# A change to a kernel

A Trainium2 kernel in raw Bass. Each change is traced through the code before it is run; then its result is given, and at the end why.

## The inputs

From the reference program:

~~~python
kernel_name = 'mk_decoder_preln_d2_seqx_r4_ca5b38'
~~~

The reference program's inputs, by name, type and shape:

~~~text
x: float32 [8, 112, 512]
ctx_2048: float32 [8, 375, 512]
mask_Bx1xSxS_fk0: float32 [8, 1, 112, 112]
mask_BxS2_bk0: bool [8, 375]
L0_attn_Wq: float32 [512, 32, 64]
L0_attn_bq: float32 [32, 64]
L0_attn_Wk: float32 [512, 8, 64]
L0_attn_bk: float32 [8, 64]
L0_attn_Wv: float32 [512, 8, 64]
L0_attn_bv: float32 [8, 64]
L0_attn_Wo: float32 [32, 64, 512]
L0_attn_bo: float32 [512]
L0_attn_sinks: float32 [32]
L0_xattn_Wq: float32 [512, 512]
L0_xattn_Wk: float32 [512, 512]
L0_xattn_Wv: float32 [512, 512]
L0_xattn_Wo: float32 [512, 512]
L0_xattn_gate: float32 [1, 32, 1, 1]
L0_ffn_router_logits: float32 [512, 8]
L0_ffn_gating_einsum: float32 [8, 2, 512, 512]
L0_ffn_linear: float32 [8, 512, 512]
L0_ffn_per_expert_scale: float32 [8]
L0_ffn_router_scale: float32 [512]
L1_attn_Wq: float32 [2048, 512]
L1_attn_Wk_down: float32 [64, 512]
L1_attn_Wk_up: float32 [512, 64]
L1_attn_Wv_down: float32 [96, 512]
L1_attn_Wv_up: float32 [512, 96]
L1_attn_k_anchor: float32 [512]
L1_attn_v_anchor: float32 [512]
L1_attn_Wo: float32 [512, 2048]
L1_ffn_amp_w: float32 [512, 512]
L1_ffn_amp_b: float32 [512]
L1_ffn_ph_w: float32 [512, 512]
L1_ffn_ph_b: float32 [512]
L1_ffn_ent_w: float32 [2, 512, 2048]
L1_ffn_ent_b: float32 [2, 2048]
L1_ffn_ent_pw: float32 [2, 2048, 512]
L1_ffn_ent_pb: float32 [2, 512]
L1_ffn_path_w: float32 [2, 2, 512, 512]
L1_ffn_path_b: float32 [2, 2, 512]
L1_ffn_phase: float32 [2, 2, 512]
L1_ffn_ln3_g: float32 [2, 512]
L1_ffn_ln3_b: float32 [2, 512]
L1_ffn_ln4_g: float32 [2, 512]
L1_ffn_ln4_b: float32 [2, 512]
~~~

## The kernel

This version passes the check below. Parts that the changes do not touch are left out, as marked.

~~~python
from contextlib import ExitStack
import numpy as np
import concourse.bass as bass
from concourse import mybir
F32 = mybir.dt.float32
U8 = mybir.dt.uint8
ALU = mybir.AluOpType
ACT = mybir.ActivationFunctionType
AX = mybir.AxisListType
NBATCH = 8
S = 112
D = 512
SC = 375
KC = 125
UB = 2
NU = NBATCH // UB
UT = UB * S
# ... lines 18 to 32 left out
    def activation(self, o, i, f, **k):
        return self.of(size(i))
    def memset(self, o, v):
        return self.of(size(o))
    def tensor_copy(self, o, i):
        return self.of(size(o))
    def tensor_reduce(self, o, i, *_, **k):
        return self.of(size(i))
    def tensor_scalar(self, o, i, *_, **k):
        return self.of(size(i))
    def tensor_tensor(self, o, i, j, *_, **k):
        return self.of(size(o))
    def scalar_tensor_tensor(self, o, i, s, j, *_, **k):
        return self.of(size(o))
    def reciprocal(self, o, i):
        return self.of(size(i))
    def bn_stats(self, o, i):
        return self.of(size(i))
    def bn_aggr(self, o, i):
        return self.of(size(i))
# ... lines 53 to 59 left out
        self.queue, self.issue, self.after = queue, issue, after
# ... lines 61 to 63 left out
class Queue:
    def __init__(self, name, sem):
        self.name, self.sem, self.ops = name, sem, []
# ... lines 67 to 74 left out
class Load:
    def __init__(self, queue, sem, issues, after, mb=0.0):
# ... lines 77 to 101 left out
def count(queues):
# ... lines 103 to 106 left out
    for q in queues:
        n = 0
        for op in q.ops:
            if op.sem is q.sem and op.used:
                n += 1
                op.value = n
def play(engine, queue):
    seen = {}
    for op in queue.ops:
# ... lines 116 to 125 left out
        if op.sem is not queue.sem:
# ... lines 127 to 133 left out
        at = sum(p.shape[1] for p in parts)
# ... lines 135 to 156 left out
    c1, s1 = np.cos(ang), np.sin(ang)
# ... lines 158 to 175 left out
NCST = CONSTS.shape[1]
COLS = {"bq": (0, 16), "bk": (16, 4), "rscale": (20, 4), "kanch": (24, 4), "wr": (28, 32), "entb": (60, 32)}
NCOL = 92
ROWS = {"bv": (0, 512), "bo": (512, 512), "sinks": (1024, 32), "gate": (1056, 32), "pes": (1088, 8),
# ... lines 180 to 183 left out
WSLOTS = 10
LEAD = 8000
# ... lines 186 to 190 left out
def program(nc, a, out, stop=9):
    with ExitStack() as ctx:
        def sb(name, shape, dt=F32):
            return ctx.enter_context(nc.sbuf_tensor(name, shape, dt))
        def sem(name):
            return ctx.enter_context(nc.semaphore(name))
        PS = ctx.enter_context(nc.psum_tensor("PS", [128, 8, 512], F32))
        x = sb("x", [128, NBATCH, D])
        xT = sb("xT", [128, 4, NBATCH * S])
        W = sb("W", [128, WSLOTS, 2048])
        R = sb("R", [128, RSIZE])
        cst = sb("cst", [128, NCST])
        col = sb("col", [128, NCOL])
        row = sb("row", [128, NROW])
        st = sb("st", [128, NBATCH, 6])
        mv = sb("mv", [128, NBATCH, 2])
# ... lines 207 to 212 stand in the diff
        act = Queue("act", sem("s_act"))
# ... lines 214 to 216 left out
        def load(name, pairs, *after, q=sp):
            return Load(q, sem("d_" + name), [
                (lambda e, d=d, s=s: e.dma_start(d, s)) for d, s in pairs], after,
                sum(d.shape[0] * size(d) * 4e-6 for d, s in pairs))
        def last():
            return [q.ops[-1] for q in (pe, dve, act, pool) if q.ops]
        def C(name, lo=0, hi=128):
            at, n = CST[name]
            return cst[lo:hi, at:at + n]
        def CL(name):
            at, n = COLS[name]
            return col[:, at:at + n]
        def RW(name, hi=S):
# ... lines 230 to 232 left out
        def mm(o, l, r, start, stop_, *after):
            work[0] += 4 * size(o)
            return pe(lambda e: e.matmul(o, l, r, start=start, stop=stop_), *after)
# ... lines 236 to 238 left out
        free = [None] * 8
        def pick(banks):
            return min(banks, key=lambda n: when(free[n]))
        LOADS[0] = 0.0
# ... lines 243 to 248 stand in the diff
        read_x = [None] * NBATCH
        ncount = [0]
        def norm(b, deps, src=None, dst=None):
            src = x[0:S, b, :] if src is None else src
            k = ncount[0] % 2
            ncount[0] += 1
            dst_, w = (xn[0:S, k, :], xn_free[k]) if dst is None else (dst, None)
            o1 = dve(lambda e: e.bn_stats(st[0:S, b, :], src), deps)
            o2 = dve(lambda e: e.bn_aggr(mv[0:S, b, :], st[0:S, b, :]), o1)
            o3 = dve(lambda e: e.tensor_scalar(veps[0:S, b:b + 1], mv[0:S, b, 1:2], 1e-5, None, ALU.add), o2)
            o4 = pool(lambda e: e.tensor_tensor(rstd[0:S, b:b + 1], veps[0:S, b:b + 1], mhalf[0:S, 0:1],
                                                ALU.pow), o3, c_mh)
# ... lines 261 to 282 stand in the diff
        xT_free = [None] * NBATCH
        x_ready = [l_x[b // UB] for b in range(NBATCH)]
        def wload(name, slot, src, n, *after):
            return load(name, [(W[:, slot:slot + n, :], src)], *after)
# ... lines 287 to 293 left out
        at = [0]
        def carve(n):
            o = at[0]
            at[0] += n
            assert at[0] <= RSIZE, at[0]
            return R[:, o:o + n]
# ... lines 300 to 303 left out
        SS = carve(2 * 1792).rearrange("p (z n) -> p z n", z=2)
# ... lines 305 to 309 left out
        any0 = [4, 5, 6, 7]
# ... lines 311 to 316 left out
        def rope(bank, ba, bb, cos, sin, da, db, w_out, mmop):
            T4 = t4_buf[0]
            A = PS[:, bank, 0:UT].rearrange("p (b n) -> p b n", b=UB)
# ... lines 320 to 491 left out
        def weave(main, fill, share, lead=LEAD, anyb=(4, 5, 6, 7)):
# ... lines 493 to 517 left out
        def chain(*gens):
            for g in gens:
                yield from g
        def prep(u, banks, extra=None):
            got = []
            for i in range(UB):
                b = u * UB + i
                o5, k, v = norm(b, [x_ready[b]])
                read_x[b] = o5
                if extra:
                    extra(b)
                got.append((b, v, o5, k))
            for b, v, o5, k in got:
                yield [o5]
                put_t(b, v, [o5], pick(banks), k)
            yield [xT_ready[b]]
# ... lines 534 to 536 left out
        for _ in chain(prep(0, any0, add_bo), prep(1, any0, add_bo), project0(0, list(range(8)))):
            pass
        for u in range(NU):
            fill = []
            if u + 2 < NU:
# ... lines 542 to 547 stand in the diff
            last_q0 = [done for done in xT_free]
            l_xw = [wload(f"wx{n}", n, a["wx"][:, n:n + 1, :], 1, last_q0) for n in range(4)]
# ... lines 550 to 560 left out
            SX = carve(2 * 896).rearrange("p (z n) -> p z n", z=2)
# ... lines 562 to 572 left out
            t128 = sb("t128", [128, 128])
            Wx = [W[:, n, :].rearrange("p (k n) -> p k n", k=4) for n in range(4)]
# ... lines 575 to 581 stand in the diff
            qx_free = [None, None]
# ... lines 583 to 677 left out
            def attendx(b):
# ... lines 679 to 691 left out
                def scores(n):
# ... lines 693 to 717 left out
                    else:
# ... lines 719 to 735 left out
                        if par == 1:
# ... lines 737 to 745 stand in the diff
                        got = []
                        for half in range(2):
                            bank = pick(anyx)
                            slot = px_n[0] % 8
                            px_n[0] += 1
                            for h in range(4):
                                e_ = half * 4 + h
                                t = tr(PS[0:S, bank, h * S:(h + 1) * S], SX[0:S, zz, e_ * S:(e_ + 1) * S], S,
                                       o5, free[bank])
                            oe = evac(half, PX[0:S, slot, :], PS[0:S, bank, 0:448], t, px_free[slot])
# ... lines 756 to 770 stand in the diff
                    got = []
                    for t_ in range(3):
                        bank = pick(anyx)
                        slot = px_n[0] % 8
# ... lines 775 to 780 left out
                        free[bank] = oe
# ... lines 782 to 788 stand in the diff
                            oe, slot = got[t_]
# ... lines 790 to 812 left out
                    d6 = dve(lambda e: e.tensor_tensor(OX[0:S, c * 128:(c + 1) * 128],
                                                       OX[0:S, c * 128:(c + 1) * 128], t128[0:S, :], ALU.add),
                             d5, d3)
# ... lines 816 to 829 stand in the diff
                    t = tr(PS[:, bank, c * S:(c + 1) * S], OX[0:S, c * 128:(c + 1) * 128], S, state["o"], free[bank])
# ... lines 831 to 841 left out
                free[bk2] = xa
# ... lines 843 to 850 stand in the diff
                    fills.append(context(b + 1))
# ... lines 852 to 861 stand in the diff
            rt = sb("rt", [128, 12, 64])
# ... lines 863 to 881 stand in the diff
                ssq.append(o)
# ... lines 883 to 930 left out
            cw = dve(lambda e: e.tensor_tensor(r8(11), r8(7), RW("pes").unsqueeze(1).to_broadcast([S, 8, 8]),
                                               ALU.mult), d)
# ... lines 933 to 938 stand in the diff
            for e_ in range(8):
                Wg = W[:, 3 * (e_ % 2):3 * (e_ % 2) + 2, :].rearrange("p a (k n) -> p (a k) n", k=2)
                Wl = W[:, 3 * (e_ % 2) + 2, :].rearrange("p (k n) -> p k n", k=4)
                for h in range(2):
# ... lines 943 to 945 left out
                    for c in range(4):
# ... lines 947 to 957 left out
                        o2 = dve(lambda e, bu=bu, zs=zs, z=z, c=c: e.tensor_tensor(
                            GA[:, z, c, :], GS[:, zs, :], PS[:, bu, 0:448], ALU.mult), o1, o, ga_free[z], f_dve)
# ... lines 960 to 965 stand in the diff
                        for k in range(4):
# ... lines 967 to 969 left out
                        oa = dve(lambda e, bank=bank, b=b, sc=sc: e.scalar_tensor_tensor(
                            x[0:S, b, :], PS[0:S, bank, :], sc, x[0:S, b, :], ALU.mult, ALU.add), o, cw, accd[b])
# ... lines 972 to 982 stand in the diff
            LQ = carve(2 * 16 * UT).rearrange("p (z c a n) -> p z c a n", z=2, c=8, a=2)
# ... lines 984 to 988 left out
            LS = carve(2 * 896).rearrange("p (z n) -> p z n", z=2)
# ... lines 990 to 1008 stand in the diff
            lt_free = [None]
            def projectl(u):
# ... lines 1011 to 1042 left out
                yield
                for c in range(8):
# ... lines 1045 to 1051 stand in the diff
                    yield
                l_done[u] = (kr, vr, qr)
# ... lines 1054 to 1059 stand in the diff
            def attendl(u):
                z = u % 2
                kr, vr, qr = l_done[u]
                todo = [(i, g) for i in range(UB) for g in range(2)]
                state = {}
                def scores(n):
# ... lines 1066 to 1068 left out
                    for j in range(4):
                        for ab in range(2):
                            for r in range(2):
                                ro = slice(64 * r, 64 * r + 64)
                                o = mm(PS[0:S, 2 * zz + r, j * S:(j + 1) * S], LQ[ro, z, 4 * g + j, ab, tk],
# ... lines 1074 to 1080 stand in the diff
                        PS[0:S, 2 * zz:2 * zz + 2, 0:448].rearrange("p r (j n) -> p r j n", j=4),
                        C("causal", 0, S).unsqueeze(1).unsqueeze(1).to_broadcast([S, 2, 4, S]), ALU.add),
                        o, lss_free[zz], f_dve)
# ... lines 1084 to 1102 stand in the diff
                        bank = pick(anyl)
                        slot = lp_n[0] % 4
                        lp_n[0] += 1
                        for j in range(4):
                            h = 4 * r + j
                            t = tr(PS[0:S, bank, j * S:(j + 1) * S], LS[0:S, zz, h * S:(h + 1) * S], S, o4, free[bank])
# ... lines 1109 to 1114 stand in the diff
                        yield oe
# ... lines 1116 to 1121 left out
                        d3 = dve(lambda e, r=r, bank=bank: e.tensor_tensor(
                            LO[0:S, r * 512:(r + 1) * 512].rearrange("p (h n) -> p h n", h=4),
                            PS[0:S, bank, :].rearrange("p (h n) -> p h n", h=4),
                            sm[:, 2, 4 * r:4 * r + 4].unsqueeze(2).to_broadcast([S, 4, 128]), ALU.mult),
# ... lines 1126 to 1132 stand in the diff
                        yield dd[half]
# ... lines 1134 to 1142 left out
                    lo_free[0] = t
# ... lines 1144 to 1150 stand in the diff
                             o, x_ready[b])
# ... lines 1152 to 1181 stand in the diff
            scale5 = float(np.float32(1.0) / np.sqrt(np.float32(512)))
            any5 = [5, 6, 7]
            c5_free = [None] * 2
            l_c5 = [None] * 8
# ... lines 1186 to 1214 stand in the diff
                    bank = pick(any5)
# ... lines 1216 to 1219 left out
                    sv = S5[0:S, z, :]
# ... lines 1221 to 1227 stand in the diff
                                                   accum_out=s5[0:S, b, 2:3]), o)
# ... lines 1229 to 1257 left out
                for b in range(NBATCH + 1):
                    if b < NBATCH:
# ... lines 1260 to 1270 stand in the diff
                            yield l_ent[l, j]
                        for m in range(4):
                            o = mm(PS[:, m, :], wT[:, m * 128:(m + 1) * 128], pw, k == 0, k == 15, l_ent[l, j],
# ... lines 1274 to 1280 stand in the diff
                        elif kk == 3:
# ... lines 1282 to 1289 left out
                    free[4] = oe
# ... lines 1291 to 1304 stand in the diff
            else:
                weave(readout(), products(), SHARE5)
        if stop >= 6:
# ... lines 1308 to 1310 left out
            H = carve(NBATCH * D).rearrange("p (b n) -> p b n", b=NBATCH)
# ... lines 1312 to 1343 stand in the diff
                        o = mm(PS[0:S, bank, :], xT[:, k, b * S:(b + 1) * S], w[:, k, :], k == 0, k == 3,
                               xT_ready[b], l_ap, free[bank])
# ... lines 1346 to 1380 stand in the diff
                p1 = W[:, 5 + l, :].rearrange("p (k n) -> p k n", k=4)
                m0 = rb(f"ph{l}0", 128).unsqueeze(1).to_broadcast([128, 4, D])
                m1_ = rb(f"ph{l}1", 128).unsqueeze(1).to_broadcast([128, 4, D])
                d0 = dve(lambda e: e.tensor_tensor(p0, p0, m0, ALU.mult), mod, l_pw[l])
                q0 = dve(lambda e: e.tensor_tensor(p1, p1, m1_, ALU.mult), mod, l_pw[l])
                wp = dve(lambda e: e.tensor_tensor(p0, p0, p1, ALU.add), d0, q0)
                d0 = pool(lambda e: e.tensor_tensor(rb(f"pb{l}0"), rb(f"pb{l}0"), rb(f"ph{l}0"), ALU.mult), mod, l_rb)
# ... lines 1388 to 1401 stand in the diff
                r1 = pool(lambda e: e.tensor_tensor(y, hb, rb(bias), ALU.add), hr[b], y_free[z], wd)
                bank = b % 4
                for k in range(4):
                    o = mm(PS[0:S, bank, :], xT[:, k, b * S:(b + 1) * S], w[:, k, :], k == 0, k == 3,
                           xT_ready[b], wd, free[bank])
                xT_free[b] = o
                r2 = dve(lambda e: e.tensor_tensor(y, PS[0:S, bank, :], y, ALU.add), o, r1)
                free[bank] = r2
                o1 = dve(lambda e: e.bn_stats(st[0:S, b, :], y), r2)
                o2 = dve(lambda e: e.bn_aggr(mv[0:S, b, :], st[0:S, b, :]), o1)
                o3 = dve(lambda e: e.tensor_scalar(veps[0:S, b:b + 1], mv[0:S, b, 1:2], 1e-5, None, ALU.add), o2)
                o4 = pool(lambda e: e.tensor_tensor(rstd[0:S, b:b + 1], veps[0:S, b:b + 1], mhalf[0:S, 0:1],
                                                    ALU.pow), o3, c_mh)
                return l, part, b, z, o4
            def finish(l, part, b, z, o4):
                hb = H[0:S, b, :]
                y = TS[0:S, z, :]
                gn, bn = (f"g3{l}", f"b3{l}") if part == 0 else (f"g4{l}", f"b4{l}")
                o5 = dve(lambda e: e.tensor_scalar(y, y, mv[0:S, b, 0:1], rstd[0:S, b:b + 1], ALU.subtract,
                                                   ALU.mult), o4)
                r3 = dve(lambda e: e.tensor_tensor(y, y, rb(gn), ALU.mult), o5, l_rb)
                r4 = pool(lambda e: e.tensor_tensor(hb, y, rb(bn), ALU.add), r3, xT_ready[b])
                y_free[z] = r4
                hr[b] = r4
# ... lines 1426 to 1443 stand in the diff
        count(queues)
        block = ctx.enter_context(nc.Block())
        @block.sync
        def _(e):
            play(e, sp)
            for s_ in stores:
                e.wait_ge(s_.sem, s_.value)
# ... lines 1451 to 1481 left out
    ln = i["L0_ffn_linear"].reshape(8, 4, 128, 512).transpose(0, 2, 1, 3)
# ... lines 1483 to 1528 left out
~~~

## The check

Each version is built for the chip and then run in the instruction-level simulator with its race detector on. The run must end, and the outputs must be finite and agree with the reference within bounds. A version can fail by a data race, a semaphore race, a deadlock, NaN or inf, wrong values, a read of memory that it has not written, or a refusal by the build. The simulator fills memory that was never written with NaN and refuses most reads of bytes that still belong to an earlier tile.

## Change 1, to the kernel above

~~~diff
--- before.py
+++ after.py
@@ -207,6 +207,7 @@
         rstd = sb("rstd", [128, NBATCH])
         veps = sb("veps", [128, NBATCH])
         mhalf = sb("mhalf", [128, 16])
+        pad = sb("pad", [128, 4])
         xn = sb("xn", [128, 2, D])
         pe = Queue("pe", sem("s_pe"))
         dve = Queue("dve", sem("s_dve"))
@@ -243,6 +244,7 @@
         l_c = load("cst", [(cst[:, :], a["consts"]), (col[:, :], a["cols"]), (row[:, :], a["rows"])])
         l_x = [load(f"x{u}", [(x[0:S, u * UB:(u + 1) * UB, :], a["x"][:, u * UB:(u + 1) * UB, :])])
                for u in range(NU)]
+        c_pad = pool(lambda e: e.memset(pad[:, :], 0.0))
         c_mh = pool(lambda e: e.memset(mhalf[:, :], -0.5))
         xn_free = [None, None]
         xT_ready = [None] * NBATCH
@@ -261,22 +263,25 @@
             o5 = dve(lambda e: e.tensor_scalar(dst_, src, mv[0:S, b, 0:1], rstd[0:S, b:b + 1],
                                                ALU.subtract, ALU.mult), o4, w)
             return o5, k, dst_
-        def norm_t(b, deps, bank, src=None):
-            o5, k, v = norm(b, deps, src)
-            read_x[b] = o5
-            return put_t(b, v, [o5], bank, k)
-        def put_t(b, v, deps, bank, k=None, eng=None):
+        def stats(b, deps):
+            o1 = dve(lambda e: e.bn_stats(st[0:S, b, :], x[0:S, b, :]), deps)
+            o2 = dve(lambda e: e.bn_aggr(mv[0:S, b, :], st[0:S, b, :]), o1)
+            return dve(lambda e: e.tensor_scalar(veps[0:S, b:b + 1], mv[0:S, b, 1:2], 1e-5, None, ALU.add), o2)
+        def scaled(b, deps):
+            k = ncount[0] % 2
+            ncount[0] += 1
+            v = xn[0:S, k, :]
+            o5 = dve(lambda e: e.tensor_scalar(v, x[0:S, b, :], mv[0:S, b, 0:1], rstd[0:S, b:b + 1],
+                                               ALU.subtract, ALU.mult), deps, xn_free[k])
+            return o5, k, v
+        def put_t(b, v, deps, bank, k=None):
             for c in range(4):
                 t = tr(PS[:, bank, c * S:(c + 1) * S], v[:, c * 128:(c + 1) * 128], S, deps, free[bank], l_c)
             if k is not None:
                 xn_free[k] = t
-            e_ = act if eng is None else eng
             src_ = PS[:, bank, 0:4 * S].rearrange("p (c n) -> p c n", c=4)
             dst_ = xT[:, :, b * S:(b + 1) * S]
-            if e_ is act:
-                o = act(lambda e: e.activation(dst_, src_, ACT.Copy), t, xT_free[b])
-            else:
-                o = dve(lambda e: e.tensor_copy(dst_, src_), t, xT_free[b])
+            o = act(lambda e: e.activation(dst_, src_, ACT.Copy), t, xT_free[b])
             free[bank] = o
             xT_ready[b] = o
             return o
@@ -542,6 +547,8 @@
                 fill.append(prep(u + 2, any0, add_bo))
             if u + 1 < NU:
                 fill.append(project0(u + 1, any0))
+            elif stop >= 2:
+                fill.append(prep(0, any0))
             weave(attend0(u), chain(*fill), SHARE0)
         if stop >= 2:
             fence = last()
@@ -575,7 +582,7 @@
             l_mk = load("mask", [(MK[0:S], a["mask"])], fence)
             o_tg = act(lambda e: e.activation(tg[:, :], RW("gate", 128), ACT.Tanh), fence)
             ones_x = pool(lambda e: e.memset(VX[0:S, :, :, :, 16:17], 1.0), fence)
-            f_dve = dve(lambda e: e.tensor_copy(veps[0:1, 0:1], veps[0:1, 0:1]), fence)
+            f_dve = dve(lambda e: e.tensor_copy(pad[0:1, 0:1], pad[0:1, 2:3]), fence, c_pad)
             l_ct = [None] * NBATCH
             ct_free = [None, None]
             kc_free = [None, None]
@@ -737,9 +744,8 @@
                             qm_free[c % 2] = o
                             masks(c + 2)
                         state[n] = ops
-                def values(n):
+                def turned(n):
                     c, kind = tasks[n]
-                    pvb = 6 + c % 2
                     if kind == 0:
                         zz = c % 2
                         o5 = state[n]
@@ -756,15 +762,7 @@
                             free[bank] = oe
                             got.append((oe, slot))
                         sx_free[zz] = t
-                        for half in range(2):
-                            oe, slot = got[half]
-                            yield oe
-                            for h in range(4):
-                                ln = 4 * half + h
-                                o = mm(PS[0:S, pvb, ln * 17:ln * 17 + 17], PX[0:S, slot, h * S:(h + 1) * S],
-                                       VX[0:S, z, i, 8 * c + ln, :], True, True, oe, ones_x, free[pvb])
-                            px_free[slot] = o
-                        return
+                        return got
                     par = kind - 1
                     zz = (c * 2 + par) % 2
                     ops = state[n]
@@ -782,7 +780,24 @@
                         got.append((oe, slot))
                         yield
                     p_free[zz] = t
-                    yield oe
+                    return got
+                def values(n):
+                    c, kind = tasks[n]
+                    pvb = 6 + c % 2
+                    got = turn[n]
+                    if kind == 0:
+                        for half in range(2):
+                            oe, slot = got[half]
+                            yield oe
+                            for h in range(4):
+                                ln = 4 * half + h
+                                o = mm(PS[0:S, pvb, ln * 17:ln * 17 + 17], PX[0:S, slot, h * S:(h + 1) * S],
+                                       VX[0:S, z, i, 8 * c + ln, :], True, True, oe, ones_x, free[pvb])
+                            px_free[slot] = o
+                        return
+                    par = kind - 1
+                    ops = state[n]
+                    yield got[2][0]
                     for r in range(4):
                         ln = 2 * r + par
                         for t_ in range(3):
@@ -816,14 +831,17 @@
                     state["o"] = d6
                 masks(0)
                 masks(1)
-                for n in range(len(tasks) + 1):
+                turn = {}
+                for n in range(len(tasks) + 2):
                     if n < len(tasks):
                         if tasks[n][1] == 0:
                             yield qm_done[tasks[n][0] % 2]
                         yield from scores(n)
-                    if n >= 1:
+                    if 1 <= n <= len(tasks):
                         yield state[n - 1]
-                        yield from values(n - 1)
+                        turn[n - 1] = yield from turned(n - 1)
+                    if n >= 2:
+                        yield from values(n - 2)
                 yield state["o"]
                 bank = pick(anyx)
                 for c in range(4):
@@ -843,8 +861,8 @@
                 x_ready[b] = xa
                 kc_free[zc] = px_free[(px_n[0] - 1) % 8]
                 qx_free[z] = px_free[(px_n[0] - 1) % 8]
-            for _ in chain(prep(0, anyx), projectx(0), context(0)):
-                pass
+            weave(projectx(0), context(0), 1.5)
+            moe_stats = []
             for b in range(NBATCH):
                 fills = []
                 if b + 1 < NBATCH:
@@ -852,10 +870,12 @@
                 if b % UB == 0 and b // UB + 1 < NU:
                     fills += [prep(b // UB + 1, anyx), projectx(b // UB + 1)]
                 weave(attendx(b), chain(*fills), SHAREX if len(fills) > 1 else 0.5 * SHAREX)
+                if b == NBATCH - 2:
+                    l_e0 = wload("we0", 0, a["we"][0], 3, pe.ops[-1])
+                moe_stats.append(stats(b, x_ready[b]))
         if stop >= 3:
             fence = last()
             at[0] = 0
-            ACC = carve(NBATCH * D).rearrange("p (b n) -> p b n", b=NBATCH)
             GA = carve(2 * 4 * 448).rearrange("p (z c n) -> p z c n", z=2, c=4)
             GS = carve(2 * 448).rearrange("p (z n) -> p z n", z=2)
             sq = carve(D)
@@ -863,19 +883,25 @@
             wr2 = sb("wr2", [128, 4, 8])
             ss8 = sb("ss8", [128, 8])
             f_act = act(lambda e: e.activation(sq[0:1, 0:1], cst[0:1, 0:1], ACT.Copy), fence)
-            f_dve = dve(lambda e: e.tensor_copy(veps[0:1, 0:1], veps[0:1, 0:1]), fence)
+            f_dve = dve(lambda e: e.tensor_copy(pad[0:1, 0:1], pad[0:1, 2:3]), fence, c_pad)
             l_we = [None] * 8
             def load_e(x_, *after):
                 l_we[x_] = wload(f"we{x_}", 3 * (x_ % 2), a["we"][x_], 3, *after)
-            load_e(0, fence)
+            l_we[0] = l_e0
             load_e(1, fence)
+            o4 = pool(lambda e: e.tensor_tensor(rstd[0:S, 0:8], veps[0:S, 0:8], mhalf[0:S, 0:8], ALU.pow),
+                      moe_stats, c_mh, fence)
+            normed = {0: scaled(0, [o4, x_ready])}
             wr_o = [dve(lambda e, k=k: e.tensor_scalar(
                 wr2[:, k, :], CL("wr")[:, 8 * k:8 * k + 8], CL("rscale")[:, k:k + 1], None, ALU.mult))
                 for k in range(4)][-1]
             ssq = []
             for b in range(NBATCH):
-                norm_t(b, [x_ready[b], fence], 4 + b % 2)
-                k = (ncount[0] - 1) % 2
+                if b + 1 < NBATCH:
+                    normed[b + 1] = scaled(b + 1, o4)
+                o5, k, v = normed[b]
+                read_x[b] = o5
+                put_t(b, v, [o5], (b + 2) % 8, k)
                 o = act(lambda e, b=b, k=k: e.activation(sq[0:S, :], xn[0:S, k, :], ACT.Square,
                                                          accum_out=ss8[0:S, b:b + 1]), read_x[b], f_act, ssq[-1:])
                 xn_free[k] = [xn_free[k], o]
@@ -933,6 +959,16 @@
             gs_free, ga_free = [None, None], [None, None]
             accd = list(x_ready)
             nb = [0]
+            LQS, LOS = [6, 7, 8, 2], [0, 9, 3, 4]
+            l_lq, l_lo = [None] * 4, [None] * 4
+            def load_l(n, *after):
+                l_lq[n] = wload(f"w1q{n}", LQS[n], a["w1q"][:, n:n + 1, :], 1, *after)
+            def load_lo(n, *after):
+                l_lo[n] = wload(f"w1o{n}", LOS[n], a["w1o"][:, n:n + 1, :], 1, *after)
+            if stop >= 4:
+                for n in range(3):
+                    load_l(n, fence)
+                load_lo(1, fence)
             def nbank():
                 nb[0] += 1
                 return nb[0] % 8
@@ -960,6 +996,9 @@
                         free[bu] = o2
                         gs_free[zs] = o2
                         ga.append(o2)
+                    if e_ == 7:
+                        for n in range(4):
+                            xT_free[4 * h + n] = o
                     for i in range(4):
                         b = h * 4 + i
                         bank = nbank()
@@ -972,11 +1011,18 @@
                         free[bank] = oa
                         accd[b] = oa
                     ga_free[z] = o
+                    if e_ == 7:
+                        for n in range(4):
+                            x_ready[4 * h + n] = accd[4 * h + n]
+                    if (e_, h) == (7, 0) and stop >= 4:
+                        l_prep = prep(0, list(range(8)))
+                        next(l_prep)
                 if e_ + 2 < 8:
                     load_e(e_ + 2, o)
-            for b in range(NBATCH):
-                x_ready[b] = accd[b]
-                xT_free[b] = o
+                if e_ == 6 and stop >= 4:
+                    load_l(3, o)
+                    l_ls = load("w1s", [(W[:, 1, 0:1664], a["w1s"])], o)
+                    load_lo(0, o)
         if stop >= 4:
             fence = last()
             at[0] = 0
@@ -990,19 +1036,18 @@
             LP = carve(4 * 448).rearrange("p (z n) -> p z n", z=4)
             LO = carve(1024)
             LOT = carve(8 * S).rearrange("p (t n) -> p t n", t=8)
-            ls = sb("ls", [128, 2, 3, 8])
-            l_lq = [wload(f"w1q{n}", n, a["w1q"][:, n:n + 1, :], 1, fence) for n in range(4)]
-            l_ls = load("w1s", [(W[:, 8, 0:1664], a["w1s"])], fence)
-            l_lo = wload("w1o", 4, a["w1o"], 4, fence)
+            ls = sb("ls", [128, 3, 3, 8])
+            load_lo(2, fence)
+            load_lo(3, fence)
             f_act = act(lambda e: e.activation(LT[0:1, 0, 0:1], cst[0:1, 0:1], ACT.Copy), fence)
-            f_dve = dve(lambda e: e.tensor_copy(veps[0:1, 0:1], veps[0:1, 0:1]), fence)
-            f_pool = pool(lambda e: e.memset(veps[0:1, 1:2], 0.0), fence)
-            Wlq = W[:, 0:4, :].rearrange("p a (c k n) -> p (a c) k n", c=2, k=4)
-            Wlo = W[:, 4:8, :].rearrange("p a (t n) -> p (a t) n", n=D)
-            kd_w = W[:, 8, 0:256].rearrange("p (k n) -> p k n", k=4)
-            vd_w = W[:, 8, 256:640].rearrange("p (k n) -> p k n", k=4)
-            ku_w = W[0:64, 8, 640:1152]
-            vu_w = W[0:96, 8, 1152:1664]
+            f_dve = dve(lambda e: e.tensor_copy(pad[0:1, 0:1], pad[0:1, 2:3]), fence, c_pad)
+            f_pool = pool(lambda e: e.memset(pad[0:1, 1:2], 0.0), fence)
+            Wlq = [W[:, n, :].rearrange("p (c k n) -> p c k n", c=2, k=4) for n in LQS]
+            Wlo = [W[:, n, :].rearrange("p (t n) -> p t n", n=D) for n in LOS]
+            kd_w = W[:, 1, 0:256].rearrange("p (k n) -> p k n", k=4)
+            vd_w = W[:, 1, 256:640].rearrange("p (k n) -> p k n", k=4)
+            ku_w = W[0:64, 1, 640:1152]
+            vu_w = W[0:96, 1, 1152:1664]
             l_free = [None, None]
             anyl = [4, 5, 6, 7]
             l_done = [None] * NU
@@ -1045,7 +1090,7 @@
                     bank = pick(anyl)
                     for ab in range(2):
                         for k in range(4):
-                            o = mm(PS[:, bank, ab * UT:(ab + 1) * UT], Wlq[:, c, k, ab * 128:ab * 128 + 128],
+                            o = mm(PS[:, bank, ab * UT:(ab + 1) * UT], Wlq[c // 2][:, c % 2, k, ab * 128:ab * 128 + 128],
                                    xT[:, k, tok], k == 0, k == 3, xr, l_lq[c // 2], free[bank])
                     qr[c] = rope(bank, 0.0, 0.0, C("l1cos"), C("l1sin"), LQ[:, z, c, 0, :], LQ[:, z, c, 1, :],
                                  [l_free[z], f_pool], o)
@@ -1054,6 +1099,7 @@
                 for i in range(UB):
                     xT_free[u * UB + i] = o
             lss_free, lp_free = [None, None], [None] * 4
+            sm_free = [None] * 3
             lo_free, lot_free = [None], [None]
             lp_n = [0]
             scale1 = float(np.float32(1.0) / np.sqrt(np.float32(128)))
@@ -1074,7 +1120,7 @@
                                        LK[ro, z, g, ab, tk], ab == 0, ab == 1, qr[4 * g + j], kr[g],
                                        free[2 * zz + r])
                         yield
-                    sm = ls[0:S, zz]
+                    sm = ls[0:S, n % 3]
                     v3 = LS[0:S, zz, :].rearrange("p (h n) -> p h n", h=8)
                     o1 = dve(lambda e: e.tensor_tensor(
                         LS[0:S, zz, :].rearrange("p (r j n) -> p r j n", r=2, j=4),
@@ -1084,19 +1130,17 @@
                     for r in range(2):
                         free[2 * zz + r] = o1
                     o2 = dve(lambda e: e.tensor_reduce(sm[:, 0, :], v3, AX.X, ALU.max, negate=True), o1,
-                             lss_free[zz])
+                             sm_free[n % 3])
                     o3 = dve(lambda e: e.tensor_scalar(sm[:, 1, :], sm[:, 0, :], scale1, None, ALU.mult), o2)
                     for h in range(8):
                         o4 = act(lambda e, h=h: e.activation(
                             v3[:, h, :], v3[:, h, :], ACT.Exp, bias=sm[:, 1, h:h + 1], scale=scale1,
                             accum_out=sm[:, 2, h:h + 1]), o3, f_act)
                     state[n] = o4
-                def values(n):
-                    i, g = todo[n]
-                    b = u * UB + i
+                def turned(n):
                     zz = n % 2
                     o4 = state[n]
-                    sm = ls[0:S, zz]
+                    sm = ls[0:S, n % 3]
                     rc = dve(lambda e: e.reciprocal(sm[:, 2, :], sm[:, 2, :]), o4)
                     got = []
                     for r in range(2):
@@ -1109,6 +1153,13 @@
                         oe = evac(r, LP[0:S, slot, :], PS[0:S, bank, 0:448], t, lp_free[slot])
                         free[bank] = oe
                         got.append((oe, slot))
+                    lss_free[zz] = t
+                    return got, rc
+                def values(n):
+                    i, g = todo[n]
+                    b = u * UB + i
+                    got, rc = turn[n]
+                    sm = ls[0:S, n % 3]
                     dd = []
                     for r in range(2):
                         oe, slot = got[r]
@@ -1126,7 +1177,7 @@
                             o, rc, lo_free[0])
                         free[bank] = d3
                         dd.append(d3)
-                    lss_free[zz] = [t, d3]
+                    sm_free[n % 3] = d3
                     lastpv = o
                     oes = []
                     for half in range(2):
@@ -1144,7 +1195,7 @@
                     yield oes
                     bo_ = pick(anyl)
                     for c in range(8):
-                        o = mm(PS[0:S, bo_, :], LOT[:, c, :], Wlo[:, g * 8 + c, :], c == 0, c == 7, oes, l_lo,
+                        o = mm(PS[0:S, bo_, :], LOT[:, c, :], Wlo[2 * g + c // 4][:, c % 4, :], c == 0, c == 7, oes, l_lo,
                                free[bo_])
                     lot_free[0] = o
                     xa = dve(lambda e: e.tensor_tensor(x[0:S, b, :], x[0:S, b, :], PS[0:S, bo_, :], ALU.add),
@@ -1152,30 +1203,42 @@
                     free[bo_] = xa
                     x_ready[b] = xa
                     return lastpv
-                for n in range(5):
+                turn = {}
+                for n in range(6):
                     if n < 4:
                         yield [free[2 * (n % 2)], free[2 * (n % 2) + 1]]
                         yield from scores(n)
-                    if n >= 1:
+                    if 1 <= n <= 4:
                         yield state[n - 1]
-                        lp = yield from values(n - 1)
+                        turn[n - 1] = turned(n - 1)
+                    if n >= 2:
+                        lp = yield from values(n - 2)
                 l_free[z] = lp
-            for _ in chain(prep(0, anyl), projectl(0)):
+            for _ in chain(l_prep, projectl(0)):
                 pass
+            l_ent = {}
+            def load_ent(l, j, *after):
+                l_ent[l, j] = load(f"ent{l}{j}", [(W[:, j, :], a["entwT"][l][:, j, :]),
+                                                  (W[:, 4 + j, :], a["entpw"][l][:, j, :])], *after)
             for u in range(NU):
                 fill = chain(prep(u + 1, anyl), projectl(u + 1)) if u + 1 < NU else iter(())
                 weave(attendl(u), fill, SHAREL)
+                if u == NU - 2 and stop >= 5:
+                    load_ent(0, 1, pe.ops[-1])
+                    load_ent(0, 2, pe.ops[-1])
         if stop >= 5:
             fence = last()
             at[0] = 0
             C5 = carve(2 * 1500).rearrange("p (z k n) -> p z k n", z=2, k=4)
             M5 = carve(2 * 1536).rearrange("p (z t n) -> p z t n", z=2, t=3)
             MF = carve(3000).rearrange("p (b n) -> p b n", b=8)
-            NB = carve(3000).rearrange("p (b n) -> p b n", b=8)
+            NB = carve(2 * SC).rearrange("p (z n) -> p z n", z=2)
+            T5 = carve(2 * D).rearrange("p (k n) -> p k n", k=2)
             S5 = carve(2 * SC).rearrange("p (z n) -> p z n", z=2)
             P5 = carve(2 * 3 * S).rearrange("p (z t n) -> p z t n", z=2, t=3)
             mu = carve(8 * SC // 4).bitcast(U8)
-            keep = at[0]
+            keep = max(at[0], 13312)
+            at[0] = keep
             BC = carve(2 * D).rearrange("p (k n) -> p k n", k=2)
             RA = carve(6 * D).rearrange("p (k n) -> p k n", k=6)
             s5 = sb("s5", [128, 8, 4])
@@ -1186,29 +1249,44 @@
             def load5(b):
                 l_c5[b] = load(f"c5{b}", [(C5[:, b % 2], a["ctxT"][b]), (M5[0:KC, b % 2], a["ctx"][b])],
                                fence, c5_free[b % 2])
-            l_ent = {}
-            def load_ent(l, j, *after):
-                l_ent[l, j] = load(f"ent{l}{j}", [(W[:, j, :], a["entwT"][l][:, j, :]),
-                                                  (W[:, 4 + j, :], a["entpw"][l][:, j, :])], *after)
             l_mu = load("mu", [(mu[0:S, :], a["cmask"])], fence)
             load5(0)
             load_ent(0, 0, fence)
-            load_ent(0, 1, fence)
             load5(1)
-            load_ent(0, 2, fence)
             load_ent(0, 3, fence)
             l_ra = load("rows2a", [(RA, a["rows2"][:, 0:6, :])], fence)
             m1 = dve(lambda e: e.tensor_copy(MF[0:S, :, :], mu[0:S, :].rearrange("p (b n) -> p b n", b=8)),
                      l_mu, fence)
-            m2 = dve(lambda e: e.tensor_scalar(NB[0:S, :, :], MF[0:S, :, :], -1.0, 1e30, ALU.add, ALU.mult), m1)
             m3 = dve(lambda e: e.tensor_reduce(s5[0:S, :, 3], MF[0:S, :, :], AX.X, ALU.max), m1)
             s5_free = [None, None]
             p5_free = [None, None]
+            def cos_sin(v, s_, c_, scale, ops, w=None):
+                hi = v.shape[0]
+                o1 = act(lambda e: e.activation(s_, v, ACT.Sin, scale=scale / 2), ops, w, fence)
+                o2 = act(lambda e: e.activation(c_, v, ACT.Abs), ops, w, fence)
+                o3 = act(lambda e: e.activation(c_, c_, ACT.Sin, bias=C("halfpi", 0, hi), scale=-scale / 2), o2)
+                o4 = dve(lambda e: e.tensor_tensor(c_, c_, s_, ALU.subtract), o3, o1)
+                o5 = dve(lambda e: e.tensor_tensor(c_, c_, s_, ALU.mult), o4)
+                return dve(lambda e: e.tensor_scalar(v, c_, 2.0, 1.0, ALU.mult, ALU.add), o5)
+            mod = []
             def readout():
                 pend = {}
+                def modes():
+                    for n in range(4):
+                        ph = RA[:, 2 + n, :]
+                        u = T5[:, 0, :]
+                        d = dve(lambda e, ph=ph: e.tensor_scalar(u, ph, float(1 / (2 * np.pi)), 12582912.0, ALU.mult,
+                                                                 ALU.add), l_ra, mod[-1:])
+                        d = dve(lambda e: e.tensor_scalar(u, u, -12582912.0, None, ALU.add), d)
+                        d = dve(lambda e, ph=ph: e.scalar_tensor_tensor(ph, u, -6.28125, ph, ALU.mult, ALU.add), d)
+                        d = dve(lambda e, ph=ph: e.scalar_tensor_tensor(
+                            ph, u, -float(2 * np.pi - 6.28125), ph, ALU.mult, ALU.add), d)
+                        mod.append(cos_sin(ph, u, T5[:, 1, :], 1.0, d))
                 def scores5(b):
                     z = b % 2
                     o5, k, v = norm(b, [x_ready[b]])
+                    m2 = dve(lambda e: e.tensor_scalar(NB[0:S, z, :], MF[0:S, b, :], -1.0, 1e30, ALU.add, ALU.mult),
+                             m1)
                     yield o5
                     put_t(b, v, [o5], pick(any5), k)
                     yield [xT_ready[b], l_c5[b]]
@@ -1221,7 +1299,7 @@
                     o = dve(lambda e: e.tensor_tensor(sv, PS[0:S, bank, 0:SC], MF[0:S, b, :], ALU.mult), o, m2,
                             s5_free[z])
                     free[bank] = o
-                    o = dve(lambda e: e.tensor_tensor(sv, sv, NB[0:S, b, :], ALU.add), o)
+                    o = dve(lambda e: e.tensor_tensor(sv, sv, NB[0:S, z, :], ALU.add), o)
                     o = dve(lambda e: e.tensor_reduce(s5[0:S, b, 0:1], sv, AX.X, ALU.max, negate=True), o)
                     o = dve(lambda e: e.tensor_scalar(s5[0:S, b, 1:2], s5[0:S, b, 0:1], scale5, None, ALU.mult), o)
                     o = act(lambda e: e.activation(sv, sv, ACT.Exp, bias=s5[0:S, b, 1:2], scale=scale5,
@@ -1260,11 +1338,13 @@
                         yield from scores5(b)
                     if b >= 1:
                         yield from values5(b - 1)
+                    if b == 6:
+                        modes()
             wc_done = [None, None]
             def products():
                 for l in range(2):
                     for k in range(16):
-                        j, kk = divmod(k, 4)
+                        j, kk = (1, 2, 0, 3)[k // 4], k % 4
                         wT = W[:, j, kk * D:(kk + 1) * D]
                         pw = W[:, 4 + j, kk * D:(kk + 1) * D]
                         if kk == 0:
@@ -1274,7 +1354,7 @@
                                    free[m], fence)
                             if m % 2:
                                 yield
-                        eb = CL("entb")[:, 16 * l + k:16 * l + k + 1].to_broadcast([128, S])
+                        eb = CL("entb")[:, 16 * l + 4 * j + kk:16 * l + 4 * j + kk + 1].to_broadcast([128, S])
                         o = mm(PS[0:S, 4, :], eb, pw, k == 0, k == 15, free[4])
                         if kk == 3 and l == 0:
                             load_ent(1, j, o)
@@ -1291,14 +1371,13 @@
                     got.append(oe)
                     wc_done[l] = got
                     yield
-            l_rest = []
+            l_rest = {}
             def load_rest(j, *after):
                 if j == 0:
-                    l_rest.append(load("ampph", [(W[:, 0, :], a["ampph"][:, 0, :]), (W[:, 4, :], a["ampph"][:, 1, :])],
-                                       *after))
+                    l_rest[0] = load("ampph", [(W[:, 0, :], a["ampph"][:, 0, :]), (W[:, 4, :], a["ampph"][:, 1, :])], *after)
                 elif j < 3:
-                    l_rest.append(load(f"path{j}", [(W[:, j, :], a["pathw"][j - 1][:, 0, :]),
-                                                    (W[:, 4 + j, :], a["pathw"][j - 1][:, 1, :])], *after))
+                    l_rest[j] = load(f"path{j}", [(W[:, j, :], a["pathw"][j - 1][:, 0, :]),
+                                                  (W[:, 4 + j, :], a["pathw"][j - 1][:, 1, :])], *after)
             if stop == 5:
                 for _ in readout():
                     pass
@@ -1312,32 +1391,28 @@
             TS = carve(4 * D).rearrange("p (k n) -> p k n", k=4)
             assert at[0] <= keep
             f_act = act(lambda e: e.activation(TS[0:1, 0, 0:1], cst[0:1, 0:1], ACT.Copy), fence)
-            f_dve = dve(lambda e: e.tensor_copy(veps[0:1, 0:1], veps[0:1, 0:1]), fence)
-            f_pool = pool(lambda e: e.memset(veps[0:1, 1:2], 0.0), fence)
+            f_dve = dve(lambda e: e.tensor_copy(pad[0:1, 0:1], pad[0:1, 2:3]), fence, c_pad)
+            f_pool = pool(lambda e: e.memset(pad[0:1, 1:2], 0.0), fence)
             l_rb = load("rows2b", [(RB, a["rows2"][:, 6:20, :])], fence)
-            l_ap, *l_pw = l_rest
+            l_ap, l_pw = l_rest[0], [l_rest[1], l_rest[2]]
             def rb(name, hi=S):
                 n = ROW2.index(name)
                 return RA[0:hi, n, :] if n < 6 else RB[0:hi, n - 6, :]
             def amp(b):
                 return W[0:S, 3 + 4 * (b // 4), (b % 4) * D:(b % 4 + 1) * D]
-            def cos_sin(v, s_, c_, scale, ops, w=None):
-                hi = v.shape[0]
-                o1 = act(lambda e: e.activation(s_, v, ACT.Sin, scale=scale / 2), ops, w, f_act)
-                o2 = act(lambda e: e.activation(c_, v, ACT.Abs), ops, w, f_act)
-                o3 = act(lambda e: e.activation(c_, c_, ACT.Sin, bias=C("halfpi", 0, hi), scale=-scale / 2), o2)
-                o4 = dve(lambda e: e.tensor_tensor(c_, c_, s_, ALU.subtract), o3, o1)
-                o5 = dve(lambda e: e.tensor_tensor(c_, c_, s_, ALU.mult), o4)
-                return dve(lambda e: e.tensor_scalar(v, c_, 2.0, 1.0, ALU.mult, ALU.add), o5)
+            def entering(b):
+                put_t(b, normed[b][2], [normed[b][0]], 4 + b % 2, normed[b][1])
             hr = [None] * NBATCH
+            pre = [None] * NBATCH
+            y_free = [None] * 4
             Wa = W[:, 0, :].rearrange("p (k n) -> p k n", k=4)
             Wp_ = W[:, 4, :].rearrange("p (k n) -> p k n", k=4)
-            normed = {0: norm(0, [x_ready[0]])}
-            for b in range(NBATCH):
+            normed = {0: norm(0, [x_ready[0]]), 1: norm(1, [x_ready[1]])}
+            def amp_phase(b):
                 if b + 1 < NBATCH:
-                    normed[b + 1] = norm(b + 1, [x_ready[b + 1]])
-                o5, k, v = normed[b]
-                put_t(b, v, [o5], 4 + b % 2, k)
+                    entering(b + 1)
+                if b + 2 < NBATCH:
+                    normed[b + 2] = norm(b + 2, [x_ready[b + 2]])
                 got = []
                 for bank, w in ((2 * (b % 2), Wa), (2 * (b % 2) + 1, Wp_)):
                     for k in range(4):
@@ -1346,35 +1421,28 @@
                     got.append((o, bank))
                 xT_free[b] = o
                 (oa, ba), (op, bp) = got
-                d1 = dve(lambda e, b=b, ba=ba: e.tensor_tensor(amp(b), PS[0:S, ba, :], rb("ampb"), ALU.add),
+                d1 = dve(lambda e: e.tensor_tensor(amp(b), PS[0:S, ba, :], rb("ampb"), ALU.add),
                          oa, l_ra, fence)
                 free[ba] = d1
-                d2 = dve(lambda e, b=b, bp=bp: e.tensor_tensor(H[0:S, b, :], PS[0:S, bp, :], rb("phb"), ALU.add), op)
+                d2 = dve(lambda e: e.tensor_tensor(H[0:S, b, :], PS[0:S, bp, :], rb("phb"), ALU.add), op)
                 free[bp] = d2
-                a1 = act(lambda e, b=b: e.activation(amp(b), amp(b), ACT.Sigmoid), d1)
-                a2 = act(lambda e, b=b: e.activation(H[0:S, b, :], H[0:S, b, :], ACT.Tanh), d2)
+                pre[b] = (d1, d2)
+            def bounded(b):
+                a1 = act(lambda e: e.activation(amp(b), amp(b), ACT.Sigmoid), pre[b][0])
+                a2 = act(lambda e: e.activation(H[0:S, b, :], H[0:S, b, :], ACT.Tanh), pre[b][1])
                 hr[b] = [a1, a2]
             cs_free = [None, None]
-            for b in range(NBATCH):
+            def wave(b):
                 z = b % 2
-                a3 = cos_sin(H[0:S, b, :], TS[0:S, 2 * z, :], TS[0:S, 2 * z + 1, :], float(np.pi), hr[b], cs_free[z])
+                if b == 4:
+                    y_free[:] = [list(cs_free)] * 4
+                    cs_free[:] = [xT_free[7], xT_free[7]]
+                room = TS if b < 4 else W[:, 0, :].rearrange("p (k n) -> p k n", k=4)
+                a3 = cos_sin(H[0:S, b, :], room[0:S, 2 * z, :], room[0:S, 2 * z + 1, :], float(np.pi), hr[b],
+                             cs_free[z])
                 cs_free[z] = a3
-                hr[b] = pool(lambda e, b=b: e.tensor_tensor(H[0:S, b, :], H[0:S, b, :], amp(b), ALU.mult),
+                hr[b] = pool(lambda e: e.tensor_tensor(H[0:S, b, :], H[0:S, b, :], amp(b), ALU.mult),
                              a3, hr[b])
-            for l in range(2):
-                bcomb = pool(lambda e, l=l: e.tensor_tensor(rb(f"entpb{l}"), BC[0:S, l, :], rb(f"entpb{l}"), ALU.add),
-                             wc_done[l], l_rb)
-            PH = RA[:, 2:6, :]
-            G4 = W[:, 3, :].rearrange("p (k n) -> p k n", k=4)
-            G4b = W[:, 7, :].rearrange("p (k n) -> p k n", k=4)
-            magic = 12582912.0
-            c1 = 6.28125
-            c2 = float(2 * np.pi - 6.28125)
-            d = dve(lambda e: e.tensor_scalar(G4, PH, float(1 / (2 * np.pi)), magic, ALU.mult, ALU.add), l_ra, hr)
-            d = dve(lambda e: e.tensor_scalar(G4, G4, -magic, None, ALU.add), d)
-            d = dve(lambda e: e.scalar_tensor_tensor(PH, G4, -c1, PH, ALU.mult, ALU.add), d)
-            d = dve(lambda e: e.scalar_tensor_tensor(PH, G4, -c2, PH, ALU.mult, ALU.add), d)
-            mod = cos_sin(PH, G4, G4b, 1.0, d)
             wp_done = []
             def paths(l):
                 p0 = W[:, 1 + l, :].rearrange("p (k n) -> p k n", k=4)
@@ -1388,14 +1456,25 @@
                 d1 = pool(lambda e: e.tensor_tensor(rb(f"pb{l}1"), rb(f"pb{l}1"), rb(f"ph{l}1"), ALU.mult), mod)
                 d2 = pool(lambda e: e.tensor_tensor(rb(f"pb{l}0"), rb(f"pb{l}0"), rb(f"pb{l}1"), ALU.add), d0, d1)
                 wp_done.append([wp, d2])
-            y_free = [cs_free] * 4
+            entering(0)
+            for b in range(4):
+                amp_phase(b)
+                bounded(b)
+            for b in range(4, NBATCH):
+                amp_phase(b)
+                wave(b - 4)
+            for b in range(4, NBATCH):
+                bounded(b)
+            for l in range(2):
+                bcomb = pool(lambda e, l=l: e.tensor_tensor(rb(f"entpb{l}"), BC[0:S, l, :], rb(f"entpb{l}"), ALU.add),
+                             wc_done[l], l_rb)
+            paths(0)
             t = [0]
             def product(l, part, b):
                 w = (W[:, 8 + l, :] if part == 0 else W[:, 1 + l, :]).rearrange("p (k n) -> p k n", k=4)
                 wd = [wc_done[l], bcomb] if part == 0 else wp_done[l]
                 bias = f"entpb{l}" if part == 0 else f"pb{l}0"
                 hb = H[0:S, b, :]
-                put_t(b, hb, [hr[b]], 4 + b % 2)
                 z = t[0] % 4
                 t[0] += 1
                 y = TS[0:S, z, :]
@@ -1426,18 +1505,23 @@
                 if (l, part) == (1, 1):
                     x_ready[b] = dve(lambda e: e.tensor_tensor(x[0:S, b, :], x[0:S, b, :], hb, ALU.add),
                                      r4, x_ready[b])
+            steps = [(l, part, b) for l in range(2) for part in range(2) for b in range(NBATCH)]
+            def turn_h(n):
+                b = steps[n][2]
+                put_t(b, H[0:S, b, :], [hr[b]], 4 + b % 2)
+            turn_h(0)
             pend = None
-            for l in range(2):
-                for part in range(2):
-                    if part == 1 and l == 0:
-                        paths(0)
-                    if part == 0 and l == 1:
-                        paths(1)
-                    for b in range(NBATCH):
-                        now_ = product(l, part, b)
-                        if pend:
-                            finish(*pend)
-                        pend = now_
+            for n, step_ in enumerate(steps):
+                if n < 4:
+                    wave(n + 4)
+                if n == 12:
+                    paths(1)
+                if n + 1 < len(steps):
+                    turn_h(n + 1)
+                now_ = product(*step_)
+                if pend:
+                    finish(*pend)
+                pend = now_
             finish(*pend)
         stores = [load(f"out{u}", [(out[:, u * UB:(u + 1) * UB, :], x[0:S, u * UB:(u + 1) * UB, :])],
                        x_ready[u * UB:(u + 1) * UB]) for u in range(NU)]
~~~

### Trace

**Step 1. The hunks in order.**
- `pad` is a new [128,4] tensor, memset by `c_pad`; fence ops move from `veps` to `pad`.
- `norm_t` goes; `stats` and `scaled` arrive; `put_t` always evacuates on ACT.
- `prep(0, any0)` becomes a fill of `attend0(3)`.
- Cross attention: `values` splits into `turned` and `values`, two tasks deep.
- `weave(projectx(0), context(0), 1.5)`; early load `l_e0` into W slots 0-2; `stats(b)` per batch.
- MoE: `ACC` dropped, one pow for all batches, transposes in bank `(b+2)%8`, early `w1q`, `w1o`, `w1s` loads, `l_prep` begun in expert 7.
- Latent attention: slots `LQS`, `LOS`; `ls` three deep; `turned` split.
- Stage 5: `NB` two slots, `T5`, `modes`, `keep`, product order (1,2,0,3).
- Stage 6: amp/phase pipeline, `wave` scratch in W slot 0, `turn_h` one step ahead.

**Step 2. `pad` and `veps`.** `f_dve` copies `pad[0:1, 2:3]` to `pad[0:1, 0:1]` with `c_pad` awaited, so the source is written. `f_pool` writes column 1, disjoint from both. The move matters: `stats` leaves `veps` live across the MoE fence, where the old fence copy would touch it. Growth is 16 bytes, plus 96 for `ls`.

**Step 3. `prep(0)` inside `attend0(3)`.** At u=3 both earlier tests fail and the `elif` runs. `put_t` rewrites xT for batches 0 and 1 after `xT_free[0]` and `xT_free[1]`, left by `project0(0)`. `x_ready` for them comes from `attend0(0)`. `projectx(0)` then finds xT ready. Can interleaving `projectx(0)` with `context(0)` share a bank badly? Their bodies are left out. Both were already interleaved with `attendx`, which also uses `pick(anyx)`, so a bank held across a yield would have met that user.

**Step 4. PX slots, cross attention.** Iteration n runs `scores(n)`, `turned(n-1)`, `values(n-2)`. Tasks take 2 or 3 of 8 slots. The third allocation of task n-1 reuses the slot eight allocations earlier: two are from this task, at most three from n-2 and at most three from n-3, so that slot is the earliest of n-3 or an older one. `values(n-3)` ran one iteration earlier, and `px_free[slot]` was set there or before (printed for kind 0). Does `scores` overrun score scratch? `sx_free[zz]` and `p_free[zz]` are still set by the transposes, now in `turned`. For n = len+1, `turned` is guarded by `1 <= n <= len(tasks)`, and the last `values` runs. The return passes through `yield from`, and `values` reads `turn[n]`. Sum buffers, in left-out lines, cannot be inspected.

**Step 5. `l_e0` and the MoE statistics.** The load writes slots 0-2 after `pe.ops[-1]` at the end of b=6. Fills then included `context(7)`; `projectx(3)` ran at b=4. Only `attendx(7)` remains. If its output projection reads slot 3, the load is safe; the lines that name the matrix are left out. Expert 1 uses slots 3-5 with the full fence, which agrees with slot 3 being live to the end.

`stats(b)` awaits `x_ready[b]`, and prep fills address only later batches. The pow awaits all `moe_stats`, `c_mh` and the fence; `mhalf` has 16 columns, so `0:8` is written. GPSIMD reads SBUF only, legal.

**Step 6. MoE normalisation loop.** `scaled(0)` takes xn half k. At b=0 `scaled(1)` takes the other. At b=1 `scaled(2)` reuses k with `xn_free[k]` equal to the transpose and the Square read of batch 0. The last b=7 issues none. Banks go 2,3,4,5,6,7,0,1, each through `free[bank]`. Whether router matmuls share this loop is left out.

**Step 7. W slots across MoE and latent attention.** MoE uses 0-5. At its start slots 6,7,8 (`w1q`) and 9 (`w1o1`) load after the fence. After expert 6, whose slots are 0-2, slots 2, 1 and 0 are loaded with `o`, its last down matmul; expert 7 occupies 3-5. Matmuls finish in program order, as the Trainium skill states for TensorE, so `o` covers the earlier reads. Slots 3 and 4 load after the next fence. No slot repeats. `Wlo[2 * g + c // 4][:, c % 4, :]` equals the old index g*8+c, and `Wlq[c // 2][:, c % 2]` the old c.

At u=2 of `attendl`, entity loads fill 1,5,2,6. `projectl(3)` has been issued in full, and `attendl(3)` reads 0,9,3,4 of W.

**Step 8. `l_prep`.** At expert 7, h=0, `x_ready[0:4]` is set from `accd` before `next(l_prep)`, which issues the two norms and stops at its first yield. xT is written only on resumption. `xT_free[4h+n] = o` is taken after the gate/up loop, so `o` is the last reader of that half. The two norms rewrite `rstd` only after DVE has passed the earlier `scaled` reads.

**Step 9. Latent pipeline.** `turned` has no yield and returns a tuple; the plain call matches. LP has four slots: task n-1 takes two, n-2 holds two, n-3 is released. `scores(n)` reuses `ls` slot n%3 after `sm_free[n % 3]` from `values(n-3)`, run in iteration n-1. Across units, n=3 and the next n=0 share slot 0 and the list carries over. LS is freed by `lss_free[zz] = t`.

**Step 10. Stage 5 space.** 3000+3072+3000+750+1024+750+672+750 = 13018, so `keep` is 13312; with BC and RA 17408, against 18340 before. Stage 6 needs 4096+7168+2048 = 13312, and the assert holds exactly. `NB[z]` is written and read on DVE alone, with `m2` awaited. `modes` reads RA after `l_ra`; its T5 reuse awaits `mod[-1:]`. Bias index 16l+4j+kk follows the reordered weights, and `l_rest` is keyed by j.

**Step 11. Stage 6.** `amp_phase(0)` enters batch 1, then norms batch 2 into the half freed by `entering(0)`. `wave(4)` runs at n=0 and sets `y_free` from waves 2 and 3 before replacing `cs_free` with `xT_free[7]`. Is that the last read of slot 0? `amp_phase(7)` set it after both weight products, and `turn_h(0)` does not touch it. Closed. TS gets products only after waves 2 and 3, and later waves use W slot 0.

`turn_h(n+1)` at n=3 needs `hr[4]`, produced by `wave(4)` at n=0. At n=7 it rewrites xT for batch 0 after product 0's `xT_free`. `finish` writes H after that batch's own `xT_ready`. `paths(1)` at n=12 precedes its first use at n=24.

**Step 12. Weighing.** No fault follows from printed lines. The riskiest new access is the load of expert 0 into slots 0-2 during `attendx(7)`; its `pe.ops[-1]` wait covers the issued projections, and slot 3 is left to the fence in `load_e(1, fence)`. Residual risk lies in unseen cross-attention scratch, the output weight slot and router banks. The forecast is that the version passes.

Verdict before the run: it passes the check (chance of passing: 77 in 100).

### Result

The version passed the check.

## Why change 1 passed

A near version failed with a data race:

~~~text
RaceCondition: Single-core race (core 0)
WRITE(R) without proper synchronization with prior op WRITE(R) which is Activation instruction #853, but this WRITE is only synchronized with Activation instructions through #852.
Prior Instruction I-15294 : ACT Activation wait:S[s_pool]>=216 out=[dt.float32@R_set+6072:[[18816, 1], [1, 1]]] in=[dt.float32@cst_set:[[1609, 1], [1, 1]], 0, 1, 0] func=ActivationFunctionType.Copy 
Current Instruction I-12780 : DVE TensorCopy wait:S[s_pool]>=216 out=[dt.float32@R_set+6072:[[18816, 112], [1, 3000]]] in=[dt.uint8@R_set+49072:[[75264, 112], [1, 3000]]]  update:S[s_dve]++1
  Fil
~~~

From that version to this one:

~~~diff
--- before.py
+++ after.py
@@ -1243,5 +1243,4 @@
             RA = carve(6 * D).rearrange("p (k n) -> p k n", k=6)
             s5 = sb("s5", [128, 8, 4])
-            f_act = act(lambda e: e.activation(MF[0:1, 0, 0:1], cst[0:1, 0:1], ACT.Copy), fence)
             scale5 = float(np.float32(1.0) / np.sqrt(np.float32(512)))
             any5 = [5, 6, 7]
~~~

The near version put an extra ACT write at the head of stage 5: `f_act = act(lambda e: e.activation(MF[0:1, 0, 0:1], cst[0:1, 0:1], ACT.Copy), fence)`. Next, `m1` writes all of `MF` on DVE, waiting only for `l_mu, fence`. The fence was taken before `f_act`, so it covers ACT through #852, while `f_act` is #853.

The message names the pair. Both outputs start at `R_set+6072`, and C5 plus M5 take 3000 + 3072 = 6072 elements, so that is `MF`. The second write is 3000 long, 8 × 375, read from `mu` at byte 49072, or element 12268. Both instructions show the same wait, `S[s_pool]>=216`.

The deciding rule comes from the code and the message: a fence orders only what was issued before it, and the Trainium skill says engines synchronize only through semaphores.

This version has no such write. `m1` still awaits `fence`, which covers the earlier users of R, and the `cos_sin` moved into stage 5 waits for `fence` itself: `ops, w, fence`. In `modes` its `ops` is the DVE result `d`, so ACT's scratch writes follow the DVE writes to `T5`. The kernel before the change has no `f_act` there either.

On a chip. No chip run of this version is shown, and a pass in the simulator leaves that open.

The trace in hindsight. The forecast was right. Step 10 comes nearest to the deciding place: its sums recount to 13018, 17408, 18340 and 13312, and its `T5` reuse closes on `mod[-1:]`. But it never asks which ACT operation precedes `m1` on `MF`, nor notes that `cos_sin` now waits for `fence` instead of `f_act`; the near fault was not examined.

Steps 3, 4, 5 and 6 rested partly on left-out lines: the bodies of `projectx` and `context`, the task order and sum buffers, the cross output weight slot, and the router banks. The pass settles those doubts for the simulator only.

To carry over. When a stage over reused memory adds a small marker write after the fence, check that the first full write of those bytes from another engine waits for the marker as well; the fence taken earlier does not cover it.
